# A change to a kernel

A Trainium2 kernel in raw Bass for eight cores. Each change is traced through the code before it is run; then its result is given, and at the end why.

## The inputs

From the reference program:

~~~python
kernel_name = 'mk_decoder_postln_d2_seqx_r8_44b737'
~~~

The reference program's inputs, by name, type and shape, before any split over the cores:

~~~text
x: float32 [32, 64, 256]
ctx_1024: float32 [32, 64, 128]
mask_BxS2_bf1: bool [32, 64]
L0_attn_Wq: float32 [256, 256]
L0_attn_Wk: float32 [16, 256]
L0_attn_Wv: float32 [16, 256]
L0_attn_Wo: float32 [256, 256]
L0_xattn_Wq: float32 [256, 2048]
L0_xattn_Wk: float32 [128, 2048]
L0_xattn_Wv: float32 [128, 2048]
L0_xattn_Wo: float32 [2048, 256]
L0_xattn_gq: float32 [128]
L0_xattn_gk: float32 [128]
L0_ffn_w_gate: int8 [256, 1024]
L0_ffn_w_up: int8 [256, 1024]
L0_ffn_w_down: int8 [1024, 256]
L0_ffn_s_gate: float32 [1024]
L0_ffn_s_up: float32 [1024]
L0_ffn_s_down: float32 [256]
L1_attn_Wq_c: float32 [256, 64]
L1_attn_Wq_up: float32 [64, 2048]
L1_attn_Wk: float32 [256, 128]
L1_attn_Wv: float32 [256, 128]
L1_attn_W_comp: float32 [4096, 128]
L1_attn_q_norm_w: float32 [128]
L1_attn_k_norm_w: float32 [128]
L1_attn_sink: float32 [16]
L1_attn_Wg: float32 [4, 512, 256]
L1_attn_Wo: float32 [1024, 256]
L1_xattn_Wq: float32 [256, 2048]
L1_xattn_Wk: float32 [128, 1024]
L1_xattn_Wv: float32 [128, 1024]
L1_xattn_Wo: float32 [2048, 256]
L1_ffn_wq_gate: int32 [704, 256]
L1_ffn_s_gate: float32 [704]
L1_ffn_wq_up: int32 [704, 256]
L1_ffn_s_up: float32 [704]
L1_ffn_wq_down: int32 [256, 704]
L1_ffn_s_down: float32 [256]
~~~

## The kernel

This version passes the check below. Parts that the changes do not touch are left out, as marked.

~~~python
from contextlib import ExitStack
import concourse.bass as bass
from concourse import mybir
F32 = mybir.dt.float32
BF16 = mybir.dt.bfloat16
F32R = mybir.dt.float32r
I32 = mybir.dt.int32
I8 = mybir.dt.int8
U8 = mybir.dt.uint8
ALU = mybir.AluOpType
ACT = mybir.ActivationFunctionType
AX = mybir.AxisListType
NCORES = 8
P = 128
B, T, D = 32, 64, 256
CB = B // NCORES
CN = CB * T
NT = CN // P
KD = D // P
H, HD = 16, 128
NP = H // 2
NU = H // 4
KV = 8
NB = 4
W1 = T + NB
NEG = -1e30
LN_EPS = 1e-5
FF0 = 1024 // P
# ... lines 29 to 35 stand in the diff
    early = [("k0", i) for i in range(8)] + turned0(0) + turned0(1)
    for p in range(NP):
        early += valued0(p) + turned0(p + 2)
# ... lines 39 to 50 stand in the diff
STEPS, STEP_AT = step_order()
class Order:
    def __init__(self, eng, sem):
        self.eng, self.sem, self.n = eng, sem, 0
    def count(self, ins):
        ins.then_inc(self.sem, 1)
        self.n += 1
        return self.n
    def then(self, ins):
        self.eng.wait_ge(self.sem, self.count(ins))
def build(nc, a, out):
    ctx = ExitStack()
    step_no = {name: n for name, (n, _, _) in STEP_AT.items()}
    with ctx:
        def sb(name, shape, dt=F32):
            return ctx.enter_context(nc.sbuf_tensor(name, shape, dt))
        def sem(name):
            return ctx.enter_context(nc.semaphore(name))
# ... lines 69 to 72 left out
        def view(region, at, *shape):
            n = 1
            for s in shape:
                n *= s
            v = region[:, at:at + n]
            if len(shape) == 2:
                v = v.rearrange("p (a b) -> p a b", b=shape[1])
            if len(shape) == 3:
                v = v.rearrange("p (a b c) -> p a b c", b=shape[1], c=shape[2])
            return v
        S1 = sb("S1", [P, 8192])
        S2, S2r = two_types("S2", 4096)
        S3 = sb("S3", [P, 8192])
        S4 = sb("S4", [P, 4096])
        S5 = sb("S5", [P, 4096])
        S6, S6r = two_types("S6", 6144)
        S7, S7r = two_types("S7", 6144)
# ... lines 90 to 96 stand in the diff
        PT = sb("PT", [P, 1024])
        OT = sb("OT", [P, 2048])
        HL, HLr = two_types("HL", 2048)
        small = sb("small", [P, 640])
        identb = sb("identb", [P, P], BF16)
# ... lines 102 to 110 left out
        sinkexp8 = sb("sinkexp8", [P, NU, 8])
# ... lines 112 to 117 left out
        mv = sb("mv", [P, NT, 2])
        std, rstd = sb("std", [P, NT]), sb("rstd", [P, NT])
        cks = sb("cks", [16, 4])
        eps5, eps6, eps6b, minus128 = (sb(n, [P, 1]) for n in ("eps5", "eps6", "eps6b", "minus128"))
        ps = ctx.enter_context(nc.psum_tensor("ps", [P, 8, 512], F32))
# ... lines 123 to 137 stand in the diff
        VO = S3[:].rearrange("p (q b n) -> p q b n", b=CB, n=D)
        kT0, comp_w, kT1 = view(S4, 0, H, CN), view(S4, 0, 16 * KD, HD), view(S4, 0, KV, CN)
        kraw, qT = view(S5, 0, NT, H, HD), view(S5, 0, H, CN)
        a0q_w, rot0, a0o_w = view(S6, 0, 2 * KD, D), view(S6, 1024, 2, D), view(S6, 1536, KD, D)
        k0T, q0T, v0bd = view(S6, 2048, CN), view(S6, 2304, 2, CN), view(S6, 2816, CB, 32)
        kbd, e0 = view(S6, 2944, CB, 8 * T), view(S6, 4992, 2, 8 * T)
        wg_w, wo_w = view(S6, 0, H, D), view(S6, 4096, 8, D)
        f1d = [view(S6r, 0, 6, D), view(S6r, 6 * D, 6, D)]
        W0 = S7r
        f0g_w, f0u_w, f0d_w = view(W0, 0, KD, 1024), view(W0, 2048, KD, 1024), view(W0, 4096, FF0, D)
        f1g = [view(S7r, 2 * KD * FF1P * s, KD, FF1P) for s in range(2)]
        f1u = [view(S7r, 2 * KD * FF1P * s + KD * FF1P, KD, FF1P) for s in range(2)]
# ... lines 150 to 155 stand in the diff
        raw0 = view(HL, 0, 1536).bitcast(I32)
        SQ = view(OT, 0, 2, 4, CN)
        silu_b = view(OT, 0, 2, CN)
# ... lines 159 to 173 left out
        (d_x, d_first, d_early, d_a0, d_a0o, d_xv, d_xq, d_const, d_f0, d_l1, d_l1o, d_up, d_comp, d_x1, d_kw, d_x1q, d_f1, d_ck, d_out) = (
            sem("d_" + n) for n in ("x", "first", "early", "a0", "a0o", "xv", "xq", "const", "f0", "l1", "l1o", "up", "comp", "x1", "kw",
                                    "x1q", "f1", "ck", "out"))
        d_xk, d_xo = [sem(f"d_xk{i}") for i in range(2)], [sem(f"d_xo{i}") for i in range(2)]
        v_own, a_own, g_own = sem("v_own"), sem("a_own"), sem("g_own")
        const_v, const_g, const_a = sem("const_v"), sem("const_g"), sem("const_a")
        step_mm, step_free = sem("step_mm"), {b: sem(f"step_free{b}") for b in (0, 1, 7)}
        xt_psum, xt_ready = sem("xt_psum"), sem("xt_ready")
        y_done, y_read, ln_var, ln_log, ln_std, ln_done = (sem(n) for n in ("y_done", "y_read", "ln_var", "ln_log", "ln_std", "ln_done"))
        a0_w, a0_qmm, a0_kmm, a0_vmm, a0_q, a0_k, a0_vbd, a0_kbd = (
# ... lines 184 to 190 stand in the diff
        f_xhi, f_xlo, f_mm, f_silu, f_hid, f_hhi, f_hlo, f_down = (
            [sem(f"f{i}_{n}") for i in range(2)] for n in ("xhi", "xlo", "mm", "silu", "hid", "hhi", "hlo", "down"))
        (l_qcmm, l_qc, l_kmm, l_kcp, l_vmm, l_ckmm, l_cksum, l_ksq, l_ksum, l_kln, l_krs, l_keys, l_v, l_ckss, l_ckln, l_ckrs, l_ckv, l_ckT) = (
            sem("l_" + n) for n in ("qcmm", "qc", "kmm", "kcp", "vmm", "ckmm", "cksum", "ksq", "ksum", "kln", "krs", "keys", "v", "ckss", "ckln",
# ... lines 195 to 197 left out
        def unit(n, *more):
            U = Unit()
            U.s_done, U.s_free, U.exp, U.p_ready, U.t_done, U.pt_ready, U.o_done = (
                sem(f"{n}_{w}") for w in ("s_done", "s_free", "exp", "p_ready", "t_done", "pt_ready", "o_done"))
            return U, [sem(f"{n}_{w}") for w in more]
        U0, (U0.v_done, U0.ot_v) = unit("sa0", "v_done", "ot_v")
        U1, (U1.z_ready,) = unit("xa0", "z_ready")
# ... lines 205 to 211 stand in the diff
            return ps[:, i, 0:n]
        def step_bank(*step):
            return STEP_AT[step][1]
        def wait_copied(eng, *step):
            _, b, use = STEP_AT[step]
            eng.wait_ge(step_free[b], use)
# ... lines 218 to 220 left out
        def _(sp):
            def load(dst, src, s):
                sp.dma_start(dst, src).then_inc(s, 16)
# ... lines 224 to 232 left out
            load(X[:].rearrange("p t d -> p (t d)"), a["x"], d_x)
            load(late[:], a["late"], d_const)
            load(vmask8[:].rearrange("p t k -> p (t k)"), a["mask"], d_const)
            load(S2[:], a["x0_q"], d_xq)
            load(raw0, a["f0"], d_f0)
# ... lines 238 to 244 stand in the diff
            load(S2[:], a["x1_q"], d_x1q)
            sp.wait_ge(U1.s_done, NU)
            load(S4[:], a["l1_comp"], d_comp)
            sp.wait_ge(y_done, 3)
            load(kwB, a["kw_row"].partition_broadcast(16), d_kw)
            sp.wait_ge(l_ckv, 1)
            for b in range(CB):
                sp.dma_start(vals[T:W1, b, :], ckv[NB * b:NB * b + NB, :]).then_inc(d_ck, 16)
            sp.wait_ge(step_mm, step_no["v1", NP - 1, 1] + 1)
# ... lines 254 to 262 left out
        def _(g):
# ... lines 264 to 270 left out
            for b in range(CB):
                g.tensor_tensor(kbd[:, b, :].rearrange("p (h k) -> p h k", k=T),
                                k0T[:, b * T:(b + 1) * T].unsqueeze(1).broadcast_to([P, 8, T]),
                                headmask.unsqueeze(2).broadcast_to([P, 8, T]), ALU.mult).then_inc(a0_kbd, 1)
            for i in range(8):
# ... lines 276 to 278 left out
                g.tensor_tensor(ksq[:, i, :], raw, raw, ALU.mult).then_inc(k_sq, 1)
            g.wait_ge(d_f0, 16)
            for c in range(N_F0):
                cut = slice(768 * c, 768 * c + 768)
                g.tensor_copy(W0[:, cut], raw0.bitcast(I8)[:, cut]).then_inc(f0_cvt, 1)
            g.wait_ge(k_rs, 1)
            for i in range(8):
                t, q = i % 2, i // 2
# ... lines 287 to 297 stand in the diff
                g.tensor_tensor(x1q_lo[:, :, cut], x1q_w[:, :, cut], x1q_hi[:, :, cut].bitcast(F32), ALU.subtract).then_inc(q1_wlo, 1)
            for n, (w, src, p, at) in enumerate(f1_parts):
                g.wait_ge(f1_hi, n + 1)
                lo, hi = w[1][(p,) + at], w[0][(p,) + at].bitcast(F32)
# ... lines 302 to 309 left out
            for w in f1g + f1u:
                g.tensor_scalar(w[:, :, FF1N:FF1P], ones[:].rearrange("p (k n) -> p k n", k=KD), 0.0, None, ALU.mult).then_inc(f1_cvt, 1)
        @block.tensor
        def _(pe):
            mm = pe.matmul
            issued = []
            def step(*name):
                n = len(issued)
                assert STEPS[n] == name, (STEPS[n], name)
                issued.append(name)
                _, b, use = STEP_AT[name]
                if use >= 2:
                    pe.wait_ge(step_free[b], use - 1)
                return b
# ... lines 324 to 329 left out
            def cross_keys0(i):
# ... lines 331 to 336 left out
                mm(bank(b), ctxT[:, t * P:(t + 1) * P], xk_w[:, q * 512:(q + 1) * 512], start=True, stop=True).then_inc(step_mm, 1)
# ... lines 338 to 349 left out
            def values_out(vo, p, half, o_w, slot, shared):
                b = step(vo, p, half)
                wait_copied(pe, "vt" + vo[1], slot)
                for j in range(2):
                    for l in range(2):
                        s = 2 * half + j
                        x = VT[:, slot % 2, (p % 2 if shared else l) * CN + s * T:(p % 2 if shared else l) * CN + (s + 1) * T]
                        last = mm(ps[64 * l:64 * l + 64, b, j * D:(j + 1) * D], x, o_w[:, 2 * p + l, :], start=True, stop=True,
                                  skip_group_check=True)
                last.then_inc(step_mm, 1)
# ... lines 360 to 374 left out
            def values1_pair(p):
                for half in range(2):
                    values_out("v1", p, half, x1o_w, p // 2, True)
            def keys1(i):
# ... lines 379 to 381 left out
                last.then_inc(step_mm, 1)
            def queries(name, i, w):
                b = step(name, i)
                for l in range(2):
                    h = 2 * i + l
                    for k in range(KD):
                        last = mm(ps[:, b, l * CN:(l + 1) * CN], w[:, k, h * HD:(h + 1) * HD], XT[:, k, :], start=k == 0, stop=k == 1,
                                  skip_group_check=True)
                last.then_inc(step_mm, 1)
# ... lines 391 to 396 stand in the diff
                last.then_inc(q_sum, 1)
            def query_scales(n):
                pe.wait_ge(r_row, n + 1)
# ... lines 400 to 402 left out
            def score(U, u, b, w, keys, masked=False):
                if masked:
                    mm(bank(b), identb[:], vmaskb[:].rearrange("p q t l k -> p (q t l k)"), start=True, stop=False, skip_group_check=True)
                for q in range(2):
                    for t in range(NT):
                        for l in range(2):
                            h = 4 * u + 2 * q + l
                            for j in range(2):
                                s = 2 * t + j
                                if w == T:
                                    o = ps[64 * j:64 * j + 64, b, ((q * NT + t) * 2 + l) * T:((q * NT + t) * 2 + l + 1) * T]
                                else:
                                    o = ps[64 * j:64 * j + 64, b + q, (t * 2 + l) * W1:(t * 2 + l + 1) * W1]
                                last = mm(o, qT[:, h, s * T:(s + 1) * T], keys(h, s), start=not masked, stop=True, skip_group_check=True)
                last.then_inc(U.s_done, 1)
# ... lines 418 to 425 left out
            def weigh_pairs(U, L, u):
                pe.wait_ge(U.pt_ready, u + 1)
                if u == 0:
                    pe.wait_ge(y_read, L + 1)
                for q in range(2):
                    for t in range(NT):
                        for j in range(2):
                            last = mm(ps[64 * j:64 * j + 64, 6, t * D:(t + 1) * D], PTx[:, u % 2, q, t, j * T:(j + 1) * T],
                                      VO[:, 2 * u + q, 2 * t + j, :], start=u == 0 and q == 0 and t == 0, stop=u == NU - 1 and q == 1,
                                      skip_group_check=True)
# ... lines 436 to 463 left out
            for i in range(2):
                for k in range(KD):
                    last = mm(ps[:, 5, i * CN:(i + 1) * CN], a0q_w[:, k, i * P:(i + 1) * P], XT[:, k, :], start=k == 0, stop=k == 1,
                              skip_group_check=True)
# ... lines 468 to 477 left out
            for u in range(4):
# ... lines 479 to 494 left out
                if u == 0:
                    pe.wait_ge(d_a0o, 16)
                last = mm(Yp[:, t, :], OT0[:, u % 2, :], a0o_w[:, hf, :], start=u == 0, stop=hf == 1, skip_group_check=True)
# ... lines 498 to 504 stand in the diff
            def score1(u):
                for i in (2 * u, 2 * u + 1):
                    wait_copied(pe, "q0", i)
# ... lines 508 to 537 left out
            def ffn(i, weights):
# ... lines 539 to 544 left out
                for j in range(nj + 2):
# ... lines 546 to 556 left out
                    if j >= 2:
                        q, m = j - 2, sizes[j - 2]
                        pe.wait_ge(f_hhi[i], q + 1)
                        if q == 0:
                            pe.wait_ge(y_read, L + 1)
                        for n, (h, w) in enumerate(downs):
                            if h is h_lo:
                                pe.wait_ge(f_hlo[i], q + 1)
                            for t in range(NT):
                                last = mm(Yp[:, t, :], h[0:m, q % 2, t * P:(t + 1) * P], w[2][0:m, q, :],
                                          start=n == 0 and q == 0 and t == 0, stop=n == len(downs) - 1 and q == nj - 1,
                                          skip_group_check=True)
# ... lines 569 to 572 left out
            for p in (2, 3):
                values1_pair(p)
            transposes(3)
            turned1(3)
            values1_pair(4)
# ... lines 578 to 596 stand in the diff
                    m4, k = divmod(n, KD)
                    for g in range(4):
                        m = 4 * m4 + g
                        last = mm(ps[32 * g:32 * g + 16, 5, 0:HD], XT[:, k, m:CN:16], comp_w[:, KD * m + k, :], start=n == 0,
                                  stop=n == 4 * KD - 1, skip_group_check=True)
                last.then_inc(l_ckmm, 1)
            def values3():
                for b in range(CB):
                    for k in range(KD):
                        last = mm(ps[0:64, 4, b * P:(b + 1) * P], XT[:, k, b * T:(b + 1) * T], v1_w[:, k, :], start=k == 0, stop=k == 1,
                                  skip_group_check=True)
# ... lines 608 to 636 stand in the diff
                pe.wait_ge(U3.ot_a, u + 1)
# ... lines 638 to 643 stand in the diff
                    for h in range(4):
                        last = mm(ps[:, 7, half * CN:(half + 1) * CN], wg_w[:, 4 * u + h, half * P:(half + 1) * P], OTu[:, u % 2, :, h, :],
                                  start=h == 0, stop=h == 3, skip_group_check=True)
                last.then_inc(g_mm, 1)
            def project(u):
                pe.wait_ge(g_cp, u + 1)
                if u == 0:
                    pe.wait_ge(y_read, 4)
                for half in range(KD):
                    for t in range(NT):
# ... lines 654 to 662 stand in the diff
                    for t in range(NT):
                        for l in range(2):
                            last = pe.transpose(ps[0:W1, 4 + q, (t * 2 + l) * P:(t * 2 + l + 1) * P], E[:, u % 2, (q * NT + t) * 2 + l, :], ident)
                last.then_inc(U3.t_done, 1)
                if u >= 1:
                    group_product(u - 1)
# ... lines 669 to 676 stand in the diff
                        last = mm(o, vals[0:W1, 2 * t + j, :], PTl[0:W1, :, t, :, j * T:(j + 1) * T], start=True, stop=True,
                                  skip_group_check=True)
                last.then_inc(U3.v_done, 1)
                if u + 2 < NU:
# ... lines 681 to 688 left out
            def score4(u):
                for i in (2 * u, 2 * u + 1):
                    wait_copied(pe, "q1", i)
# ... lines 692 to 694 left out
            for i in range(NP):
# ... lines 696 to 708 left out
                last.then_inc(step_mm, 1)
# ... lines 710 to 730 left out
        def _(act):
            act_ = act.activation
            def step_copy(dst, step):
                n, b, _ = STEP_AT[step]
                act.wait_ge(step_mm, n + 1)
                act_(dst, bank(b), ACT.Copy).then_inc(step_free[b], 1)
# ... lines 737 to 744 left out
            def values_copy(vo, p, half):
                step_copy(VO[:, p, 2 * half:2 * half + 2, :].rearrange("p b n -> p (b n)"), (vo, p, half))
# ... lines 747 to 752 left out
            def exp0(u):
                act.wait_ge(U0.s_free, u + 1)
                act_(e0[:, u % 2, :], e0[:, u % 2, :], ACT.Exp, scale=0.25).then_inc(U0.exp, 1)
# ... lines 756 to 761 left out
            act_(q0T.rearrange("p a n -> p (a n)"), bank(5), ACT.Copy).then_inc(a0_q, 1)
# ... lines 763 to 768 left out
            for u in range(4):
# ... lines 770 to 772 left out
                act_(PT0, bank(3), ACT.Copy).then_inc(U0.pt_ready, 1)
# ... lines 774 to 779 left out
                if u == 2:
                    act.wait_ge(k_red, 8)
                    act_(kss[:], kss[:], ACT.Ln, scale=1.0 / HD, bias=eps5[:, 0:1]).then_inc(k_ln, 1)
                    act.wait_ge(k_ln, 1)
                    act_(krs0[:], kss[:], ACT.Exp, scale=-0.5).then_inc(k_rs, 1)
            def turned_keys(i):
                n, b, _ = STEP_AT["kt0", i]
                act.wait_ge(step_mm, n + 1)
                act_(kT0[:, 2 * i:2 * i + 2, :].rearrange("p h n -> p (h n)"), bank(b), ACT.Copy, scale=gqk_c).then_inc(step_free[b], 1)
            act.wait_ge(const_v, 2)
            for i in range(2):
                turned_keys(i)
            ln_rstd(0)
            for i in range(2, 8, 2):
# ... lines 794 to 801 stand in the diff
            def exp_pairs(U, u):
                act.wait_ge(U.z_ready if U is U1 else U.s_free, u + 1)
                act_(E64[:, u % 2], E64[:, u % 2], ACT.Exp, scale=HD ** -0.5).then_inc(U.exp, 1)
            def turned_pairs(U, u):
# ... lines 806 to 808 left out
                act_(PTx[:, u % 2].rearrange("p q t m -> p (q t m)"), bank(2 + u % 2), ACT.Copy).then_inc(U.pt_ready, 1)
# ... lines 810 to 830 left out
            def ffn(i, sg, xt_no, L):
# ... lines 832 to 836 left out
                act_(x_hi.rearrange("p k n -> p (k n)"), bank(7), ACT.Copy).then_inc(f_xhi[i], 1)
                for j in range(nj + 1):
                    if j < nj:
# ... lines 840 to 843 left out
                        act_(silu_b[0:m, j % 2, :], ps[0:m, 2 + j % 2, 0:CN], ACT.Silu, scale=sg[0:m, j:j + 1]).then_inc(f_silu[i], 1)
                    if j >= 1:
# ... lines 846 to 849 left out
                        act_(h_hi[0:m, (j - 1) % 2, :], silu_b[0:m, (j - 1) % 2, :], ACT.Copy).then_inc(f_hhi[i], 1)
# ... lines 851 to 854 left out
            for step_ in (("v1", 2, 0), ("v1", 2, 1), ("v1", 3, 1)):
                values_copy(*step_)
            xt_copy(3)
# ... lines 858 to 889 stand in the diff
                sw = E[:, u % 2, :, 0:T]
                act_(sw, sw, ACT.Tanh, scale=1.0 / 50.0).then_inc(U3.tanh, 1)
                act.wait_ge(U3.tanh, u + 1)
                for q in range(2):
                    for l in range(2):
                        h = 4 * u + 2 * q + l
                        x = E[:, u % 2, 4 * q:4 * q + 4, 0:T].rearrange("p (t l) k -> p l t k", l=2)[:, l]
                        act_(x, x, ACT.Exp, scale=50.0, bias=sinkneg[:, h:h + 1]).then_inc(U3.exp, 1)
                act.wait_ge(U3.cz, u + 1)
# ... lines 899 to 905 stand in the diff
                    act.wait_ge(U3.v_done, u)
                act_(PT[0:W1, :].rearrange("p (q m) -> p q m", q=2), ps[0:W1, 4:6, :], ACT.Copy).then_inc(U3.pt_ready, 1)
                act.wait_ge(U3.v_done, u + 1)
                if u >= 2:
                    act.wait_ge(U3.o_done, u - 1)
                act_(OTu[:, u % 2, 1].rearrange("p h m -> p (h m)"), bank(1), ACT.Copy).then_inc(U3.ot_a, 1)
                if u + 2 < NU:
# ... lines 913 to 919 stand in the diff
                act.wait_ge(d_f1, 32)
                part = f1_f32[:, 1024 * u:1024 * u + 1024]
                act_(part, part.bitcast(I32), ACT.Identity, bias=minus128[:, 0:1]).then_inc(f1_int, 1)
            act_(f1_tail[0:64], f1_tail[0:64].bitcast(I32), ACT.Identity, bias=minus128[0:64, 0:1]).then_inc(f1_int, 1)
# ... lines 924 to 929 left out
            act_(x_hi.rearrange("p k n -> p (k n)"), bank(7), ACT.Copy).then_inc(q1_xhi, 1)
# ... lines 931 to 936 left out
            def ffn1_high(u):
                if u == 0:
                    act.wait_ge(f1_int, 5)
                for w, src, p, at in f1_parts[u:u + 1]:
                    act_(w[0][(p,) + at], src, ACT.Copy).then_inc(f1_hi, 1)
# ... lines 942 to 951 left out
        def _(v):
            order = Order(v, v_own)
            tt, ts_, red = v.tensor_tensor, v.tensor_scalar, v.tensor_reduce
            def layer_norm(L, scale_row=None):
                v.wait_ge(y_done, L + 1)
                if scale_row is None:
                    tt(Y[:], Yp, X[:], ALU.add).then_inc(y_read, 1)
# ... lines 959 to 975 left out
            def step_wait(step):
                v.wait_ge(step_mm, step_no[step] + 1)
                return step_bank(*step)
            def values_copy(vo, p, half):
                b = step_wait((vo, p, half))
                v.tensor_copy(VO[:, p, 2 * half:2 * half + 2, :].rearrange("p b n -> p (b n)"), bank(b)).then_inc(step_free[b], 1)
# ... lines 982 to 992 left out
            for j in range(2):
                cp = v.tensor_copy(v0bd[64 * j:64 * j + 64, :, 16 * j:16 * j + 16],
# ... lines 995 to 1021 left out
            def sinks():
                order.then(ts_(sinkneg[:], sinkB, 0.0, -1.0, ALU.max, ALU.mult))
                order.then(tt(sinkexp[:], sinkB, sinkneg[:], ALU.add))
                for t in range(NT):
                    pick_t = lambda x: x[:].rearrange("p u (q t l) -> p (u q) t l", q=2, t=NT)[:, :, t, :]
                    order.then(v.tensor_copy(pick_t(sink8), sinkB.rearrange("p (q l) -> p q l", l=2)))
                    cp = v.tensor_copy(pick_t(sinkexp8), sinkexp[:].rearrange("p (q l) -> p q l", l=2))
# ... lines 1029 to 1096 left out
            def query_scales(n):
                units = (slice(0, NU // 2), slice(NU // 2, NU), slice(0, NU))[n]
                v.wait_ge(r_T, n + 1)
                for t in range(NT):
                    cp = v.tensor_copy(rq[:].rearrange("p u (q t l) -> p u q t l", q=2, t=NT)[:, units, :, t, :],
# ... lines 1102 to 1132 left out
            def ffn(i, su, xt_no):
# ... lines 1134 to 1138 left out
                for j in range(nj + 1):
                    if j < nj:
                        m = sizes[j]
                        v.wait_ge(f_silu[i], j + 1)
                        v.scalar_tensor_tensor(out=silu_b[0:m, j % 2, :], in0=ps[0:m, 4 + j % 2, 0:CN], scalar=su[0:m, j:j + 1],
                                               in1=silu_b[0:m, j % 2, :], op0=ALU.mult, op1=ALU.mult).then_inc(f_hid[i], 1)
                    if j >= 1:
                        m = sizes[j - 1]
                        v.wait_ge(f_hhi[i], j)
                        tt(h_lo[0:m, (j - 1) % 2, :], silu_b[0:m, (j - 1) % 2, :], h_hi[0:m, (j - 1) % 2, :].bitcast(F32),
                           ALU.subtract).then_inc(f_hlo[i], 1)
            ffn(0, su0, 2)
# ... lines 1151 to 1160 stand in the diff
            tt(r3(l1t2[0:32, :]), r3(ps[32:64, 3, 0:CN]), sinb[32:64], ALU.mult)
# ... lines 1162 to 1176 stand in the diff
                add = tt(ckt, ckt, ps[32 * g:32 * g + 16, 5, 0:HD], ALU.add)
# ... lines 1178 to 1199 stand in the diff
                v.wait_ge(U3.v_done, u + 1)
                if u >= 2:
                    v.wait_ge(U3.o_done, u - 1)
                v.tensor_copy(OTu[:, u % 2, 0].rearrange("p h m -> p (h m)"), bank(0)).then_inc(U3.ot_v, 1)
            def front3(u):
                e = E[:, u % 2]
                v.wait_ge(U3.s_done, u + 1)
                if u >= 2:
                    v.wait_ge(U3.t_done, u - 1)
                tt(e.rearrange("p (q g) k -> p q g k", q=2), ps[:, score_bank3(u):score_bank3(u) + 2, 0:4 * W1].rearrange("p q (g k) -> p q g k", k=W1),
                   rq[:, u, :].rearrange("p (q g) -> p q g", q=2).unsqueeze(3).broadcast_to([P, 2, 4, W1]), ALU.mult).then_inc(U3.s_free, 1)
            def compressed3(u):
                e = E[:, u % 2]
                v.wait_ge(U3.s_free, u + 1)
# ... lines 1214 to 1217 left out
                tt(c, c, over(mx[:], NB + 1), ALU.subtract).then_inc(U3.cz, 1)
            def back3(u):
                e, sw, c = E[:, u % 2], E[:, u % 2, :, 0:T], cb[:, u % 2]
                v.wait_ge(U3.exp, 4 * u + 4)
                order.then(tt(sw, sw, keep.unsqueeze(1).broadcast_to([P, 8, T]), ALU.mult))
                summed = order.count(red(sm[:], sw, AX.X, ALU.add))
                v.wait_ge(U3.cexp, u + 1)
# ... lines 1225 to 1234 left out
                tt(sw, sw, over(rs[:], T), ALU.mult).then_inc(U3.p_ready, 1)
            def group_copy(u):
                v.wait_ge(g_mm, u + 1)
                if u >= 2:
                    v.wait_ge(U3.o_done, u - 1)
                v.tensor_copy(VT[:, u % 2, :], bank(7)).then_inc(g_cp, 1)
# ... lines 1241 to 1246 stand in the diff
            for u in range(NU):
                if u >= 1:
                    group_copy(u - 1)
                if u + 1 < NU:
# ... lines 1251 to 1258 left out
            tt(x_lo.rearrange("p k n -> p (k n)"), bank(7), x_hi.rearrange("p k n -> p (k n)").bitcast(F32), ALU.subtract).then_inc(q1_xlo, 1)
# ... lines 1260 to 1269 left out
def tables():
# ... lines 1271 to 1274 left out
    key = np.arange(T)
# ... lines 1276 to 1294 left out
def layouts(i):
    import numpy as np
    g = {k: np.asarray(v) for k, v in i.items()}
    straight = np.array([0, 2, 4, 6, 1, 3, 5, 7, 8, 10, 12, 14, 9, 11, 13, 15])
    partner = np.array([1, 3, 5, 7, 0, 2, 4, 6, 9, 11, 13, 15, 8, 10, 12, 14])
    heads = 16 * np.arange(H)[:, None]
    qT, kT = g["L0_attn_Wq"].T, g["L0_attn_Wk"].T
    f = np.float32
    c = tables()
    def folded(w):
        return w.reshape(-1, P, w.shape[1]).transpose(1, 0, 2).reshape(P, -1)
    def columns(x):
        y = np.zeros(-(-x.size // P) * P, f)
        y[:x.size] = x.reshape(-1)
# ... lines 1309 to 1319 stand in the diff
        "a0_o": folded(g["L0_attn_Wo"].T),
        "x0_q": folded(g["L0_xattn_Wq"]), "x0_k": g["L0_xattn_Wk"], "x0_v": g["L0_xattn_Wv"], "x0_o": folded(g["L0_xattn_Wo"]),
# ... lines 1322 to 1332 stand in the diff
        "x1_q": folded(g["L1_xattn_Wq"]), "x1": side(g["L1_xattn_Wv"], folded(g["L1_xattn_Wo"]), g["L1_xattn_Wk"]),
        "f1": side(folded(g["L1_ffn_wq_gate"].T), folded(g["L1_ffn_wq_up"].T), folded(g["L1_ffn_wq_down"].T[:640])),
        "f1_tail": g["L1_ffn_wq_down"].T[640:],
# ... lines 1336 to 1355 left out
~~~

## The check

Each version is built for the chip and then run in the instruction-level simulator with its race detector on. The run must end, and the outputs must be finite and agree with the reference within bounds. A version can fail by a data race, a semaphore race, a deadlock, NaN or inf, wrong values, a read of memory that it has not written, or a refusal by the build. The simulator fills memory that was never written with NaN and refuses most reads of bytes that still belong to an earlier tile.

## Change 1, to the kernel above

~~~diff
--- before.py
+++ after.py
@@ -29,7 +29,7 @@
 FF1_SIZES = [128] * 5 + [64]
 FF1N = 704
 FF1P = 6 * P
-BESIDE = {2: ("v1", 5, 0), 3: ("v1", 5, 1), 4: ("v1", 6, 0), 5: ("v1", 6, 1)}
+BESIDE = {1: ("v1", 5, 0), 2: ("v1", 5, 1)}
 def step_order():
     both = (0, 1)
     turned0, valued0 = (lambda p: [("vt0", p)] if p < NP else []), (lambda p: [("v0", p, j) for j in both])
@@ -39,12 +39,15 @@
     turned1, valued1 = (lambda g: [("vt1", g)]), (lambda g: [("v1", p, j) for p in (2 * g, 2 * g + 1) for j in both])
     late = [("kt0", i) for i in range(8)] + [("q0", i) for i in range(NP)]
     late += turned1(0) + turned1(1) + valued1(0) + turned1(2) + valued1(1) + turned1(3) + valued1(2)[0:2]
-    for i in range(NP):
-        late += [("ql", i)] + ([BESIDE[i]] if i in BESIDE else [])
-    late += valued1(3)[2:4] + [("k1", i) for i in range(4)] + [("q1", i) for i in range(NP)]
-    steps, uses, at = early + late, {}, {}
+    rope = []
+    for u in range(NU):
+        rope += [("qr", u), ("qp", u), ("qn", u)] + ([BESIDE[u]] if u in BESIDE else [])
+    rope += valued1(3)
+    rest = [("k1", i) for i in range(4)] + [("q1", i) for i in range(NP)]
+    steps, uses, at = early + late + rope + rest, {}, {}
+    threes = {name: (0, 1, 7)[n % 3] for n, name in enumerate(rope)}
     for n, name in enumerate(steps):
-        b = (0, 1, 7)[n % 3] if n < len(early) else n % 2
+        b = threes[name] if name in threes else (0, 1, 7)[n % 3] if n < len(early) else n % 2
         uses[b] = uses.get(b, 0) + 1
         at[name] = (n, b, uses[b])
     return steps, at
@@ -90,7 +93,7 @@
         X = sb("X", [P, NT, D])
         first = sb("first", [P, 800])
         early = sb("early", [P, 456])
-        late = sb("late", [P, 764])
+        late = sb("late", [P, 828])
         Y = sb("Y", [P, NT, D])
         VT = sb("VT", [P, 2, 2 * CN])
         Eflat = sb("E", [P, 2 * 8 * W1])
@@ -123,15 +126,15 @@
         XT, a0k_w, a0v_w = view(first, 0, KD, CN), view(first, 512, KD, P), view(first, 768, KD, 16)
         ident, causal, headmask, ctxT = view(early, 0, P), view(early, P, T), view(early, 192, 8), view(early, 200, CN)
         keep, blockmask, cols = view(late, 0, T), view(late, 64, NB), view(late, 68, 40)
-        cos1, sin1 = view(late, 108, T)[0:64], view(late, 172, T)[0:64]
-        sd0, sd1, sinkB = view(late, 236, D), view(late, 492, D), view(late, 748, H)
+        cos1, sin1, turn1 = view(late, 108, T), view(late, 172, T)[0:64], view(late, 236, T)
+        sd0, sd1, sinkB = view(late, 300, D), view(late, 556, D), view(late, 812, H)
         HI, LO = view(HLr, 0, 1024), view(HLr, 1024, 1024)
         gq_c, gk_c, gqk_c = cols[:, 0:1], cols[:, 1:2], cols[:, 2:3]
         qw_c, kw_c, qkw_c = cols[:, 3:4], cols[:, 4:5], cols[:, 5:6]
         sg0, su0 = cols[:, 6:14], cols[:, 14:22]
         sg1, su1 = cols[:, 22:28], cols[:, 28:34]
         xk_w, xv_w, xo_w = view(S1, 0, H * HD), view(S1, 2048, H, HD), view(S1, 4096, H, D)
-        x1v_w, x1o_w, x1k_w, up_w = view(S1, 0, KV, HD), view(S1, 1024, H, D), view(S1, 5120, KV, HD), view(S1, 6144, H, HD)
+        x1v_w, x1o_w, x1k_w, up_w = view(S1, 0, KV, HD), view(S1, 1024, H, D), view(S1, 5120, KV, HD), view(S1, 6144, NU, 4, P)
         f1_f32, f1_tail = view(S1, 0, 4096), view(S1, 4096, D)
         xq_w = x1q_w = view(S2, 0, KD, H * HD)
         x1q_lo = view(S2r, 0, KD, H * HD)
@@ -150,6 +153,7 @@
         qcT, keysT, vals = view(S7, 0, CN), view(S7, 256, CB, W1), view(S7, 528, CB, HD)
         l1t1, l1t2, l1k = (view(S7, 1040 + CN * j, CN) for j in range(3))
         rotA, rotB = view(S7, 1808, 2, 2 * CN), view(S7, 2832, 2, 2 * CN)
+        keysS = view(S7, 5136, CB, W1)
         x1q_hi = view(S7r, 1040, KD, H * HD)
         ckv, ckt, kwB = view(S7, 3856, HD)[0:16], view(S7, 3984, HD)[0:16], view(S7, 4112, HD)[0:16]
         cq_w, k1_w, v1_w = view(small, 0, KD, 64), view(small, 128, KD, HD), view(small, 384, KD, HD)
@@ -184,7 +188,7 @@
             sem("a0_" + n) for n in ("w", "qmm", "kmm", "vmm", "q", "k", "vbd", "kbd"))
         k_sq, k_red, k_ln, k_rs, k_norm = (sem("k_" + n) for n in ("sq", "red", "ln", "rs", "norm"))
         q_sq, q_sum, r_ln, r_row, r_T, r_rq = (sem(n) for n in ("q_sq", "q_sum", "r_ln", "r_row", "r_T", "r_rq"))
-        rot_half, rot_done = sem("rot_half"), sem("rot_done")
+        rope_done = sem("rope_done")
         f0_cvt, f1_cvt, f1_hi, f1_int = (sem(n) for n in ("f0_cvt", "f1_cvt", "f1_hi", "f1_int"))
         q1_whi, q1_wlo, q1_xhi, q1_xlo = (sem("q1_" + n) for n in ("whi", "wlo", "xhi", "xlo"))
         g_mm, g_cp = sem("g_mm"), sem("g_cp")
@@ -205,7 +209,7 @@
         U3, (U3.tanh, U3.cz, U3.cexp, U3.v_done, U3.ot_a, U3.ot_v) = unit("sa1", "tanh", "cz", "cexp", "v_done", "ot_a", "ot_v")
         U4, _ = unit("xa1")
         def scale_bank(n):
-            return (3, 7, 7)[n]
+            return (3, 7, 6)[n]
         def score_bank3(u):
             return 4 if u == 1 else 2
         def bank(i, n=512):
@@ -238,7 +242,7 @@
             load(small[:], a["l1"], d_l1)
             sp.wait_ge(step_mm, step_no["v0", NP - 1, 1] + 1)
             load(view(S1, 0, 6144), a["x1"], d_x1)
-            load(up_w[0:64], a["l1_up"].rearrange("p (h n) -> p h n", n=HD), d_up)
+            load(view(S1, 6144, 2048), a["l1_up"], d_up)
             sp.wait_ge(y_done, 1)
             load(view(S6, 0, 6144), a["l1_o"], d_l1o)
             sp.wait_ge(step_mm, step_no["q0", NP - 1] + 1)
@@ -287,11 +291,6 @@
                 raw = kraw[:, t, 4 * q:4 * q + 4, :]
                 g.tensor_tensor(raw, raw, krs0[:, t, 4 * q:4 * q + 4].unsqueeze(2).broadcast_to([P, 4, HD]),
                                 ALU.mult).then_inc(k_norm, 1)
-            for i in range(NP):
-                g.wait_ge(rot_half, i + 1)
-                g.wait_ge(q_sq, NP + i + 1)
-                g.tensor_tensor(qT[0:64, 2 * i:2 * i + 2, :].rearrange("p h n -> p (h n)"), rotA[0:64, i % 2, :], rotB[0:64, i % 2, :],
-                                ALU.add).then_inc(rot_done, 1)
             for c in range(NU):
                 cut = slice(512 * c, 512 * c + 512)
                 g.wait_ge(q1_whi, c + 1)
@@ -391,6 +390,8 @@
             def square_sums(n, u):
                 first, last_, b = ((0, 1, scale_bank(0)), (2, 3, scale_bank(1)))[u // 2] if n == 0 else (0, NU - 1, scale_bank(2))
                 pe.wait_ge(q_sq, NP * n + 2 * u + 2)
+                if n == 1 and u == 0:
+                    pe.wait_ge(y_read, 4)
                 for g in range(4):
                     last = mm(ps[32 * g:32 * g + 32, b, 0:CN], pick[:, 32 - u:64 - u], SQ[:, u % 2, g, :], start=u == first, stop=u == last_,
                               skip_group_check=True)
@@ -498,7 +499,7 @@
                 last.then_inc(y_done if u == 3 else U0.o_done, 1)
             for i in range(8):
                 cross_keysT0(i)
-            wait_copied(pe, *max((n for n in STEPS if step_bank(*n) == 7), key=STEPS.index))
+            wait_copied(pe, *max((n for n in STEPS[:STEPS.index(("q0", 0))] if step_bank(*n) == 7), key=STEPS.index))
             transposes(1)
             pe.wait_ge(xt_ready, 1)
             pe.wait_ge(d_xq, 16)
@@ -578,19 +579,21 @@
             pe.wait_ge(xt_ready, 2)
             pe.wait_ge(d_l1, 16)
             for k in range(KD):
-                last = mm(ps[0:64, 2, 0:CN], cq_w[:, k, :], XT[:, k, :], start=k == 0, stop=k == 1)
+                for j in range(2):
+                    last = mm(ps[64 * j:64 * j + 64, 2, 0:CN], cq_w[:, k, :], XT[:, k, :], start=k == 0, stop=k == 1, skip_group_check=True)
             last.then_inc(l_qcmm, 1)
             for k in range(KD):
                 last = mm(ps[:, 3, 0:CN], k1_w[:, k, :], XT[:, k, :], start=k == 0, stop=k == 1)
             last.then_inc(l_kmm, 1)
             def score3(u):
-                pe.wait_ge(rot_done, 2 * u + 2)
+                pe.wait_ge(rope_done, 2 * u + 2)
+                wait_copied(pe, "qn", u)
                 if u == 0:
-                    pe.wait_ge(l_keys, 2)
+                    pe.wait_ge(l_keys, 4)
                     pe.wait_ge(l_v, 1)
                 if u >= 2:
                     pe.wait_ge(U3.s_free, u)
-                score(U3, u, score_bank3(u), W1, lambda h, s: keysT[:, s, :])
+                score(U3, u, score_bank3(u), W1, lambda h, s: (keysT, keysS)[h // 2 % 2][:, s, :])
             def compressed():
                 pe.wait_ge(d_comp, 16)
                 for n in range(4 * KD):
@@ -608,29 +611,37 @@
                 last.then_inc(l_vmm, 1)
                 pe.wait_ge(l_ksq, 1)
                 mm(ps[:, 2, 0:CN], ones[:], l1k, start=True, stop=True).then_inc(l_ksum, 1)
+            def rope_pair(u):
+                qr, qp = step("qr", u), step("qp", u)
+                for a in range(2):
+                    first = mm(ps[:, qr, a * CN:(a + 1) * CN], up_w[0:64, u, a, :], qcT[0:64, :], start=True, stop=True, skip_group_check=True)
+                    second = mm(ps[:, qp, a * CN:(a + 1) * CN], up_w[64:P, u, a, :], qcT[64:P, :], start=True, stop=True, skip_group_check=True)
+                first.then_inc(step_mm, 1)
+                second.then_inc(step_mm, 1)
+            def plain(u):
+                qn = step("qn", u)
+                for a in range(2):
+                    last = mm(ps[:, qn, a * CN:(a + 1) * CN], up_w[0:64, u, 2 + a, :], qcT[0:64, :], start=True, stop=True, skip_group_check=True)
+                last.then_inc(step_mm, 1)
+            compressed()
             pe.wait_ge(l_qc, 1)
             pe.wait_ge(d_up, 16)
-            for i in range(NP):
-                b = step("ql", i)
-                for l in range(2):
-                    last = mm(ps[:, b, l * CN:(l + 1) * CN], up_w[0:64, 2 * i + l, :], qcT[0:64, :], start=True, stop=True,
-                              skip_group_check=True)
-                last.then_inc(step_mm, 1)
-                if i == 0:
-                    compressed()
-                if i == 1:
+            for u in range(NU):
+                rope_pair(u)
+                plain(u)
+                if u in BESIDE:
+                    _, p, half = BESIDE[u]
+                    values_out("v1", p, half, x1o_w, p // 2, True)
+                if u == 0:
                     values3()
-                if i == 4:
+                if u == 1:
                     pe.wait_ge(l_ckv, 1)
                     pe.wait_ge(l_kcp, 1)
                     pe.transpose(ps[:, 3, 0:16], ckv, ident[0:16, 0:16]).then_inc(l_ckT, 1)
-                if i in BESIDE:
-                    _, p, half = BESIDE[i]
-                    values_out("v1", p, half, x1o_w, p // 2, True)
-                if i >= 2 and i % 2 == 0:
-                    square_sums(1, i // 2 - 1)
-                if i in (6, 7):
-                    score3(i - 6)
+                if u >= 1:
+                    square_sums(1, u - 1)
+            score3(0)
+            score3(1)
             square_sums(1, NU - 1)
             def group_product(u):
                 pe.wait_ge(U3.ot_v, u + 1)
@@ -638,6 +649,7 @@
                 if u == 0:
                     pe.wait_ge(d_l1o, 16)
                     pe.wait_ge(r_rq, 3)
+                    wait_copied(pe, "v1", NP - 1, 1)
                 else:
                     pe.wait_ge(g_cp, u)
                 for half in range(KD):
@@ -654,9 +666,10 @@
                         last = mm(Yp[:, t, :], VT[:, u % 2, half * CN + t * P:half * CN + (t + 1) * P], wo_w[:, KD * u + half, :],
                                   start=u == 0 and half == 0 and t == 0, stop=u == NU - 1 and half == KD - 1, skip_group_check=True)
                 last.then_inc(y_done if u == NU - 1 else U3.o_done, 1)
-            values_out("v1", NP - 1, 0, x1o_w, (NP - 1) // 2, True)
+            values_out("v1", NP - 2, 0, x1o_w, (NP - 2) // 2, True)
             query_scales(2)
-            values_out("v1", NP - 1, 1, x1o_w, (NP - 1) // 2, True)
+            values_out("v1", NP - 2, 1, x1o_w, (NP - 2) // 2, True)
+            values1_pair(NP - 1)
             for u in range(NU):
                 pe.wait_ge(U3.p_ready, u + 1)
                 for q in range(2):
@@ -669,8 +682,8 @@
                 pe.wait_ge(U3.pt_ready, u + 1)
                 if u == 0:
                     pe.wait_ge(d_ck, 16 * CB)
-                    for half in range(2):
-                        wait_copied(pe, "v1", NP - 1, half)
+                    wait_copied(pe, "v1", NP - 2, 1)
+                    wait_copied(pe, "v1", NP - 1, 0)
                 for t in range(NT):
                     for j in range(2):
                         o = bank(t).rearrange("p (q l m) -> p q l m", q=2, l=2)[:, :, :, j * T:(j + 1) * T]
@@ -794,8 +807,12 @@
                 turned_keys(i)
             xt_copy(1)
             def squares(n, i):
-                wait_copied(act, ("q0", "ql")[n], i)
                 u, half = divmod(i, 2)
+                if n == 0:
+                    wait_copied(act, "q0", i)
+                else:
+                    act.wait_ge(rope_done, i + 1)
+                    wait_copied(act, "qn", u)
                 if u >= 2:
                     act.wait_ge(q_sum, NU * n + u - 1)
                 act_(SQ[:, u % 2, 2 * half:2 * half + 2, :], qT[:, 2 * i:2 * i + 2, :], ACT.Square).then_inc(q_sq, 1)
@@ -858,32 +875,36 @@
             turned1(3)
             values_copy("v1", 4, 1)
             act.wait_ge(l_qcmm, 1)
-            act_(qcT[0:64, :], ps[0:64, 2, 0:CN], ACT.Copy).then_inc(l_qc, 1)
-            def query_copy(i):
-                step_copy(qT[:, 2 * i:2 * i + 2, :].rearrange("p h n -> p (h n)"), ("ql", i))
-            query_copy(0)
+            act_(qcT, ps[:, 2, 0:CN], ACT.Copy).then_inc(l_qc, 1)
+            def plain_copy(u):
+                n, b, _ = STEP_AT["qn", u]
+                act.wait_ge(step_mm, n + 1)
+                for q, rows in ((0, slice(64, P)), (1, slice(0, 64))):
+                    h = 4 * u + 2 * q
+                    cp = act_(qT[rows, h:h + 2, :].rearrange("p h n -> p (h n)"), ps[rows, b, :], ACT.Copy)
+                cp.then_inc(step_free[b], 1)
             act.wait_ge(l_kcp, 1)
             act_(l1k, ps[:, 3, 0:CN], ACT.Square).then_inc(l_ksq, 1)
-            squares(1, 0)
-            act.wait_ge(const_v, 3)
-            act_(sinkexp8[:], sinkexp8[:], ACT.Exp).then_inc(const_a, 1)
-            query_copy(1)
-            squares(1, 1)
+            plain_copy(0)
             act.wait_ge(l_cksum, 1)
             act_(ckv, ckt, ACT.Square, accum_out=cks[:, 0:1]).then_inc(l_ckss, 1)
             act.wait_ge(l_ckss, 1)
             act_(cks[:, 1:2], cks[:, 0:1], ACT.Ln, scale=1.0 / HD, bias=eps6[0:16, 0:1]).then_inc(l_ckln, 1)
             act.wait_ge(l_ckln, 1)
             act_(cks[:, 2:3], cks[:, 1:2], ACT.Exp, scale=-0.5).then_inc(l_ckrs, 1)
+            act.wait_ge(const_v, 3)
+            act_(sinkexp8[:], sinkexp8[:], ACT.Exp).then_inc(const_a, 1)
             act.wait_ge(l_ksum, 1)
             act_(l1k, ps[:, 2, 0:CN], ACT.Ln, scale=1.0 / HD, bias=eps6[:, 0:1]).then_inc(l_kln, 1)
             act.wait_ge(l_kln, 1)
             act_(l1k, l1k, ACT.Exp, scale=-0.5).then_inc(l_krs, 1)
-            for i in range(2, NP):
-                query_copy(i)
-                if i in BESIDE:
-                    values_copy(*BESIDE[i])
-                squares(1, i)
+            for u in range(NU):
+                if u + 1 < NU:
+                    plain_copy(u + 1)
+                for i in (2 * u, 2 * u + 1):
+                    squares(1, i)
+                if u + 1 in BESIDE:
+                    values_copy(*BESIDE[u + 1])
             q_scales(2, 1.0, eps6b[:, 0:1])
             def exp3(u):
                 act.wait_ge(U3.s_free, u + 1)
@@ -899,7 +920,7 @@
                 act_(cb[:, u % 2], cb[:, u % 2], ACT.Exp).then_inc(U3.cexp, 1)
             for u in range(2):
                 exp3(u)
-            values_copy("v1", 7, 1)
+                values_copy("v1", 6 + u, 1)
             for u in range(NU):
                 act.wait_ge(U3.t_done, u + 1)
                 if u >= 1:
@@ -913,7 +934,7 @@
                     exp3(u + 2)
                 if u == 0:
                     act.wait_ge(d_x1q, 16)
-                    act.wait_ge(rot_done, NP)
+                    act.wait_ge(rope_done, NP)
                     act.wait_ge(d_ck, 16 * CB)
                 cut = slice(512 * u, 512 * u + 512)
                 act_(x1q_hi[:, :, cut], x1q_w[:, :, cut], ACT.Copy).then_inc(q1_whi, 1)
@@ -1151,10 +1172,10 @@
             layer_norm(2, sd0)
             for p in range(3, 5):
                 values_copy("v1", p, 0)
-            cosb = cos1.unsqueeze(1).broadcast_to([64, CB, T])
+            cosb = cos1[0:64].unsqueeze(1).broadcast_to([64, CB, T])
             sinb = sin1.unsqueeze(1).broadcast_to([64, CB, T])
-            cosq = cos1.unsqueeze(1).broadcast_to([64, 2 * CB, T])
-            sinq = sin1.unsqueeze(1).broadcast_to([64, 2 * CB, T])
+            cosq = cos1.unsqueeze(1).broadcast_to([P, 2 * CB, T])
+            turnq = turn1.unsqueeze(1).broadcast_to([P, 2 * CB, T])
             r3 = lambda x: x.rearrange("p (b t) -> p b t", t=T)
             v.wait_ge(l_kmm, 1)
             tt(r3(l1t1[0:64, :]), r3(ps[0:64, 3, 0:CN]), cosb, ALU.mult)
@@ -1162,15 +1183,19 @@
             order.then(tt(r3(l1t2[32:64, :]), r3(ps[0:32, 3, 0:CN]), sinb[0:32], ALU.mult))
             v.tensor_copy(l1t1[64:P, :], ps[64:P, 3, 0:CN]).then_inc(l_kcp, 1)
             order.then(tt(l1t1[0:64, :], l1t1[0:64, :], l1t2[0:64, :], ALU.add))
-            def rotate(i):
-                wait_copied(v, "ql", i)
-                if i >= 2:
-                    v.wait_ge(rot_done, i - 1)
-                q = qT[:, 2 * i:2 * i + 2, :].rearrange("p h n -> p (h n)")
-                tt(r3(rotA[0:64, i % 2, :]), r3(q[0:64]), cosq, ALU.mult)
-                tt(r3(rotB[0:32, i % 2, :]), r3(q[32:64]), sinq[32:64], ALU.mult)
-                tt(r3(rotB[32:64, i % 2, :]), r3(q[0:32]), sinq[0:32], ALU.mult).then_inc(rot_half, 1)
-            rotate(0)
+            def rotate(u):
+                b = step_wait(("qr", u))
+                straight = tt(r3(rotA[:, u % 2, :]), r3(bank(b)), cosq, ALU.mult)
+                straight.then_inc(step_free[b], 1)
+                b = step_wait(("qp", u))
+                crossed = tt(r3(rotB[:, u % 2, :]), r3(bank(b)), turnq, ALU.mult)
+                crossed.then_inc(step_free[b], 1)
+                wait_copied(v, "qr", u)
+                wait_copied(v, "qp", u)
+                for q, rows in ((0, slice(0, 64)), (1, slice(64, P))):
+                    h = 4 * u + 2 * q
+                    tt(qT[rows, h:h + 2, :].rearrange("p h n -> p (h n)"), rotA[rows, u % 2, :], rotB[rows, u % 2, :],
+                       ALU.add).then_inc(rope_done, 1)
             v.wait_ge(l_ckmm, 1)
             order.then(v.tensor_copy(ckt, ps[0:16, 5, 0:HD]))
             for g in range(1, 4):
@@ -1178,22 +1203,24 @@
                 if g < 3:
                     order.then(add)
             add.then_inc(l_cksum, 1)
-            rotate(1)
+            rotate(0)
             v.wait_ge(l_vmm, 1)
             v.tensor_copy(vals[0:T, :, :].rearrange("p b n -> p (b n)"), ps[0:T, 4, :]).then_inc(l_v, 1)
             v.wait_ge(l_ckrs, 1)
             v.wait_ge(d_kw, 16)
             v.scalar_tensor_tensor(out=ckv, in0=ckt, scalar=cks[:, 2:3], in1=kwB, op0=ALU.mult, op1=ALU.mult).then_inc(l_ckv, 1)
-            rotate(2)
+            rotate(1)
             v.wait_ge(l_krs, 1)
             v.wait_ge(l_kcp, 1)
             v.scalar_tensor_tensor(out=keysT[:, :, 0:T], in0=r3(l1t1), scalar=qkw_c, in1=r3(l1k), op0=ALU.mult,
                                    op1=ALU.mult).then_inc(l_keys, 1)
-            for i in range(3, NP):
-                rotate(i)
-                if i == 5:
-                    v.wait_ge(l_ckT, 1)
-                    ts_(keysT[:, :, T:W1], ps[:, 3, 0:16].rearrange("p (b n) -> p b n", n=NB), qw_c, None, ALU.mult).then_inc(l_keys, 1)
+            rotate(2)
+            v.wait_ge(l_ckT, 1)
+            ts_(keysT[:, :, T:W1], ps[:, 3, 0:16].rearrange("p (b n) -> p b n", n=NB), qw_c, None, ALU.mult).then_inc(l_keys, 1)
+            v.wait_ge(l_keys, 2)
+            for lower, upper in ((slice(0, 64), slice(64, P)), (slice(64, P), slice(0, 64))):
+                v.tensor_copy(keysS[lower], keysT[upper]).then_inc(l_keys, 1)
+            rotate(3)
             query_scales(2)
             v.wait_ge(const_a, 1)
             def out_copy3(u):
@@ -1241,6 +1268,7 @@
             front3(0)
             compressed3(0)
             front3(1)
+            values_copy("v1", 6, 0)
             back3(0)
             compressed3(1)
             values_copy("v1", 7, 0)
@@ -1309,11 +1337,18 @@
         return y.reshape(-1, P).T
     def padded(w):
         return np.concatenate([w, np.zeros((P - w.shape[0], w.shape[1]), f)], 0)
+    def twice(w):
+        return np.concatenate([w, w], 0)
     def everywhere(x):
         return np.broadcast_to(x.reshape(1, -1), (P, x.size))
     words = lambda x: np.ascontiguousarray(x).view(np.int32)
     gap = np.zeros((P, 1), f)
     side = lambda *parts: np.concatenate(parts, 1)
+    up4 = g["L1_attn_Wq_up"].reshape(64, NU, 2, 2, HD)
+    turned = np.r_[32:64, 0:32]
+    up = np.stack([np.concatenate([up4[:, :, 0, a][..., d], up4[:, :, 1, a][..., d]], 2) for d in (np.r_[0:64], turned) for a in range(2)], 2)
+    plain = np.stack([np.concatenate([up4[:, :, 1, a][..., 64:], up4[:, :, 0, a][..., 64:]], 2) for a in range(2)], 2)
+    up = np.concatenate([up[:, :, 0:2], plain, up[:, :, 2:4]], 2)
     a0_q = np.concatenate([qT[:, (heads + straight).ravel()], qT[:, (heads + partner).ravel()]], 0)
     shared = {
         "a0_qrot": side(folded(a0_q), everywhere(c["cos0"]), everywhere(c["sin0"])),
@@ -1322,11 +1357,11 @@
         "late": side(c["keep"], c["blockmask"], columns(g["L0_xattn_gq"]), columns(g["L0_xattn_gk"]), gap,
                      columns(g["L1_attn_q_norm_w"]), columns(g["L1_attn_k_norm_w"]), gap, columns(g["L0_ffn_s_gate"]),
                      columns(g["L0_ffn_s_up"]), columns(g["L1_ffn_s_gate"]), columns(g["L1_ffn_s_up"]), np.zeros((P, 6), f),
-                     padded(c["cos1"]), padded(c["sin1"]), everywhere(g["L0_ffn_s_down"]), everywhere(g["L1_ffn_s_down"]),
+                     twice(c["cos1"]), padded(c["sin1"]), twice(-c["sin1"]), everywhere(g["L0_ffn_s_down"]), everywhere(g["L1_ffn_s_down"]),
                      everywhere(g["L1_attn_sink"])),
         "f0": side(folded(words(g["L0_ffn_w_gate"])), folded(words(g["L0_ffn_w_up"])), folded(words(g["L0_ffn_w_down"]))),
         "l1": side(folded(g["L1_attn_Wq_c"]), folded(g["L1_attn_Wk"]), folded(g["L1_attn_Wv"])),
-        "l1_up": g["L1_attn_Wq_up"],
+        "l1_up": np.concatenate([up[:, :, [0, 1, 2, 3]], up[:, :, [4, 5, 2, 3]]], 0).reshape(P, -1),
         "l1_comp": folded(g["L1_attn_W_comp"]),
         "kw_row": g["L1_attn_k_norm_w"].reshape(-1),
         "l1_o": side(folded(g["L1_attn_Wg"].reshape(H * HD, D)), folded(g["L1_attn_Wo"])),
~~~

### Trace

1. Hunks in order.
- BESIDE and step_order: "ql" steps become "qr","qp","qn" per u; `rope` rotates over banks 0,1,7.
- `late` grows 764 to 828; new view `turn1`; `up_w` becomes [P, NU, 4, P]; new `keysS` at S7 5136; `rope_done` replaces `rot_half`/`rot_done`.
- `scale_bank(2)` 7 to 6; `l1_up` load covers 128 partitions.
- GpSimd: rotation add removed.
- PE: `y_read` wait in square_sums, an early-only bank-7 wait, doubled cq product, new score3 keys, rope_pair/plain loop, new bank waits, v1 tail order.
- ACT: qcT full height, `plain_copy`, squares waits, copies moved.
- DVE: rotate on PSUM, `keysS` copies, `values_copy("v1", 6, 0)`.
- Host: `l1_up`, `late` contents.

2. Banks of `rope`. u0: qr 0, qp 1, qn 7. u1: 0, 1, 7, then v1(5,0) 0. u2: 1, 7, 0, then v1(5,1) 1. u3: 7, 0, 1. Tail: v1(6,0) 7, v1(6,1) 0, v1(7,0) 1, v1(7,1) 7. PE issues the same names in the same order, with NP-2 = 6 before `values1_pair(NP - 1)`, so the STEPS assertion holds.

3. Can different engines' increments of one `step_free` race? Bank 0 is freed by DVE (qr0, qr1), ACT (v1 5,0; qn2), then DVE (qp3). Each next writer runs `pe.wait_ge(step_free[b], use - 1)`, and each copy waits for that writer's `step_mm`. The increments form a chain.

4. `step_mm` in rope_pair: matmuls go qr a0, qp a0, qr a1, qp a1; `first` is qr a1 and `second` qp a1. The Trainium skill's TensorE page says MATMULs complete in program order, so counts n+1 and n+2 mean the right banks. The two 64-row tiles write different banks, so the row-tile collision named on its PSUM page does not arise.

5. cq product: `ps[64 * j:64 * j + 64, 2, 0:CN]` has two interleaved accumulation groups in one bank, but in quadrants 0-1 and 2-3. `start` clears per bank and quadrant, so neither loses its partial sum. `l_qcmm` rides on the last, and ACT then fills all 128 rows of qcT before `l_qc`.

6. Bank 7 at qn0: could XT readers still be there? PE has passed `pe.wait_ge(xt_ready, 2)` after transposes(3); ffn's reads gated its own products. The trimmed wait now looks at steps before q0 only; without that, it would name a later rope step and hang. Closed.

7. Bank 6 for the third scale set is also Yp's bank (`ps[:, 6, ...]` in weigh_pairs). Is LN2's read finished? `pe.wait_ge(y_read, 4)` at n == 1, u == 0 covers it. Is 4 reachable before LN3? The passing project(0) waits for 4 while LN3 itself needs project's `y_done`, so 4 is LN2's total. Later, group_product(0) waits `r_rq` 3 before project writes Yp. The body of PE query_scales is left out.

8. Weights: `up4[:, u, q, a, d]`, heads 4u+2q+a. Straight columns put q=0 rope dims in rows 0-63 and q=1 in 64-127. The plain block is reversed: q=1 low, q=0 high. `plain_copy` writes head 4u rows 64:P and head 4u+2 rows 0:64; rotate writes the complement. Concatenation gives indices 0,1 straight, 2,3 plain, 4,5 turned; the lower half takes 0-3, the upper 4,5,2,3. `up_w[64:P, u, a]` is thus turned, and `2 + a` plain. Width 4*4*128 = 2048, matching S1 6144..8192.

9. q=1 heads have their halves exchanged; score3 picks `(keysT, keysS)[h // 2 % 2]`, which is q, and keysS exchanges the halves of keysT including the T:W1 columns. It copies after `l_keys` 2; score3 waits 4. The norm weights are already in keysT before the swap. Agreement.

10. Sign of `turn1`. Old code took output rows 0-31 from source 32-63 times sin1[32:64], and 32-63 from 0-31 times sin1[0:32]. The new one indexes by output and uses -sin1; that matches if sin1 is antisymmetric in its halves, as a rotation's table is. tables() is left out.

11. Space in S7: rotA 1808..2832, rotB ..3856, ckv/ckt/kwB ..4240, x1q_hi 1040..5136, keysS 5136..5408 under 6144. f0d lies over keysS, but PE finished ffn0 first. x1q_hi overwrites rotA/rotB after `act.wait_ge(rope_done, NP)`; four rotates times two give 8. f1 parts reach keysS only in the later ffn1 conversion. `late`: 108+64*3+512+16 = 828. SBUF growth is 256 bytes; the total cannot be formed.

12. DVE legality: rotate's products have one PSUM input and one SBUF input; the adds take both SBUF inputs at the same start row. RAW on rotA is closed by `wait_copied(v, "qr", u)` and "qp". rotate(2) reuses slot 0 behind rotate(0)'s adds; rotate(1)'s own `wait_copied` waits lie between, on products issued after those adds, and so cover them.

13. Progress by hand. PE: compressed, rope0, plain0, values3. DVE: cksum, rotate(0), l_v, ckv after ACT's `l_ckrs`, which follows plain_copy(0) only. PE u1: qr1/qp1 after rotate(0), qn1 after plain_copy(0), v1(5,0) after rotate(1)'s first product. ACT: plain_copy(1), squares 0,1, copy v1(5,0). PE: transpose, square_sums(0), qr2 after qp1 freed, qn2 after v1(5,0) copied, v1(5,1) after rotate(2), which needs `l_krs`; ACT gave it before its loop. u3: qn3 waits v1(5,1)'s copy, made after squares 2,3 whose `rope_done` 3,4 came from rotate(1). squares 4 needs `q_sum` 5, given by square_sums(1,0). No cycle.

14. Tail: PE v1(6,0), scales, v1(6,1), v1(7,0), then v1(7,1) waits DVE's v1(6,0) copy. That stands after front3(1), whose scores were issued earlier. ACT copies v1(6,1) after exp3(0), so exp3(1)'s need of compressed3(1) holds no PE step that back3(0) needs. Then banks 0,1 are guarded by the waits for v1(6,1) and v1(7,0), and bank 7 by v1(7,1) in group_product(0).

15. Score banks: score3(0) uses 2,3; ksum was read before `l_krs`, the compressed transpose before `l_keys` 2. score3(1) uses 4,5; `l_v` precedes, and cksum reads precede ckv. squares(1,i) waits `rope_done` i+1, and q=half matches. ACT's `const_v` 3 wait now precedes `l_krs`; the sinks() call is not among the printed DVE lines from LN2 on, so it lies earlier.

16. Weighing: no printed fault. The riskiest new access is the sum of squares in bank 6, closed by `pe.wait_ge(y_read, 4)` and `r_rq` 3; next comes bank 7 under group_product, closed by `wait_copied(pe, "v1", NP - 1, 1)`. The remaining doubt lies in omitted lines and total space. The forecast is a pass.

Verdict before the run: it passes the check (chance of passing: 83 in 100).

### Result

The version passed the check. It also gave the right result on a Trainium2 chip.

## Why change 1 passed

A near version deadlocked:

~~~text
DeadlockException: Deadlock detected!
simulate(): machine quiescent with 27 timeline(s) still parked — deadlock:
  core 0 I-137: parked on SemWait { wait: SyncWait { sync_type: semaphore, id: 165, ant_name: Some("q1_whi"), wait_mode: sem_ge_imm, wait_value: Some(1), wait_reg: None }, receive_overhead_ns: 35 }
  core 0 I-1722: parked on SemWait { wait: SyncWait { sync_type: semaphore, id: 133, ant_name: Some("xt_psum"), wait_mode: sem_ge_imm, wait_value: Some(1), wait_reg: None }, receive_overhead_ns: 8 }
[cut]
~~~

From that version to this one:

~~~diff
--- before.py
+++ after.py
@@ -500,5 +500,5 @@
             for i in range(8):
                 cross_keysT0(i)
-            wait_copied(pe, *max((n for n in STEPS if step_bank(*n) == 7), key=STEPS.index))
+            wait_copied(pe, *max((n for n in STEPS[:STEPS.index(("q0", 0))] if step_bank(*n) == 7), key=STEPS.index))
             transposes(1)
             pe.wait_ge(xt_ready, 1)
~~~

The easiest place to break was a line that the new bank plan silently re-aims. In the old plan bank 7 was used only by early steps, so `max((n for n in STEPS if step_bank(*n) == 7), key=STEPS.index)` named the last early one. `threes` now puts qn0, qn1, qp2, qr3, v1(6,0) and v1(7,1) on bank 7. Over all of STEPS the maximum becomes v1(7,1).

PE would then wait, before `transposes(1)`, for a copy of a product that PE itself issues only much later, in `values1_pair(NP - 1)`. The slice `STEPS[:STEPS.index(("q0", 0))]` restores the early step, since the `kt0` steps before q0 use only banks 0 and 1.

The near version differs in that line alone. Its message shows a wait for `xt_psum` >= 1, likely fed by `transposes(1)` (its body is left out), and one for `q1_whi` >= 1, the GpSimd wait far downstream. PE's own parked line is not in the printed part. The rule comes from the code: an in-order queue cannot pass a wait that only its own later instruction leads to.

The old unsliced line was protected by the plan `n % 2` for every late step. The chip run covers the passing version only; no chip run of the near version is shown.

The trace in hindsight. Step 6 decided it: it says the untrimmed wait "would name a later rope step and hang", which the near run confirms; step 2 gives the bank plan that proves it.

Step 13 is false in "which follows plain_copy(0) only": `l_ckrs` also follows the `l_qcmm`, `l_kcp` and `l_cksum` waits. All are satisfied before rotate(0), so no cycle arises. Step 15 misleads in "now precedes `l_krs`": the order holds, but it is not new, because the `const_v` 3 wait already preceded it.

Step 7's total of 4, step 10's antisymmetric table, step 11's later f1 conversion and step 15's placing of `sinks()` rested on left-out lines. The result bears out values and space for this check.

To carry over. When a change moves steps to other PSUM banks, recheck each wait that picks its step by searching the plan for a bank, and confirm that PE issues the chosen step before that wait.
